# A change to a kernel

A Trainium2 kernel in raw Bass. Each change is traced through the code before it is run; then its result is given, and at the end why.

## The inputs

From the reference program:

~~~python
kernel_name = 'mk_early_fusion_d2_tok_img512_r4_9637b3'
~~~

The reference program's inputs, by name, type and shape:

~~~text
x: float32 [128, 64, 64, 3]
txt: float32 [128, 32, 128]
L0_tok_conv_w: float32 [16, 16, 15, 128]
L0_tok_conv_b: float32 [128]
L0_tok_gamma: float32 [128]
L0_tok_beta: float32 [128]
L0_tok_dense_w: float32 [128, 128]
L0_tok_dense_b: float32 [128]
L0_attn_W_in: float32 [256, 128]
L0_attn_W_x: float32 [120, 128]
L0_attn_W_dt: float32 [128, 24]
L0_attn_b_dt: float32 [128]
L0_attn_A_log: float32 [128, 48]
L0_attn_D_param: float32 [128]
L0_attn_W_out: float32 [128, 128]
L0_attn_gamma: float32 [128]
L0_attn_beta: float32 [128]
L0_ffn_router_w: float32 [128, 8]
L0_ffn_w1: float32 [8, 128, 512]
L0_ffn_b1: float32 [8, 512]
L0_ffn_w2: float32 [8, 512, 128]
L0_ffn_b2: float32 [8, 128]
L0_ffn_gamma: float32 [8, 128]
L0_ffn_beta: float32 [8, 128]
L1_attn_Wq: float32 [128, 128]
L1_attn_bq: float32 [128]
L1_attn_Wk: float32 [128, 128]
L1_attn_bk: float32 [128]
L1_attn_Wv: float32 [128, 128]
L1_attn_bv: float32 [128]
L1_attn_W1: float32 [128, 128]
L1_attn_b1: float32 [128]
L1_attn_W2: float32 [128, 128]
L1_attn_b2: float32 [128]
L1_ffn_W1: float32 [8, 128, 256]
L1_ffn_b1: float32 [8, 256]
L1_ffn_W2: float32 [8, 256, 128]
L1_ffn_b2: float32 [8, 128]
L1_ffn_Wg: float32 [128, 8]
L1_ffn_bg: float32 [8]
~~~

## The kernel

This version passes the check below. Parts that the changes do not touch are left out, as marked.

~~~python
from contextlib import ExitStack
import numpy as np
import concourse.bass as bass
# ... lines 4 to 9 stand in the diff
P = 128
B, L, D = 128, 48, 128
IMG_T, TXT_T = 16, 32
T = B * L
TILES = T // P
NG = T // 512
GT = 4
AG = T // 384
NS, DTR = 48, 24
E0, F0 = 8, 512
E1, F1 = 8, 256
KC = 9
KR = 108
TOPK = int(3 * np.log(L))
BIG = 3.0e38
# ... lines 25 to 30 stand in the diff
    out = {"ident": np.eye(P)}
    def rows(n):
        re = [(k, 0) for k in range(n // 2 + 1)]
        return re + [(k, 1) for k in range(1, n // 2)]
    def forward(n, pos, swap):
        m = np.zeros((len(pos), n))
        for r, (k, im) in enumerate(rows(n)):
            if swap and k in (0, n // 2):
                continue
            a = 2 * np.pi * k * pos / n
            m[:, r] = -np.sin(a) if im != swap else np.cos(a)
# ... lines 42 to 59 left out
    hold = np.zeros((L, 2 * L - 1))
# ... lines 61 to 81 left out
CONSTS = constants()
def after(eng, semaphore, n):
    eng.wait_ge(semaphore, n + HEAD)
class Own:
    def __init__(self, eng, semaphore, per_turn=0, spare=None):
        self.spare = spare
        self.eng, self.semaphore, self.per_turn, self.turn, self.n = eng, semaphore, per_turn, 0, 0
    def begin(self, turn):
        self.turn, self.n = turn, 0
    def done(self, ins):
        self.n += 1
        ins.then_inc(self.semaphore, 1)
    def wait(self):
        after(self.eng, self.semaphore, self.turn * self.per_turn + self.n)
    def link(self, ins):
        self.done(ins)
        self.wait()
    def hold(self):
        self.wait()
        self.eng.sem_inc(self.spare, 1)
    def end(self):
        assert self.n == self.per_turn, self.n
def build(nc, a, consts, out):
    root = ExitStack()
    def opener(ctx):
        def sb(name, shape, dt=F32):
# ... lines 108 to 114 stand in the diff
    def row_bcast(ap, n=P):
        return ap.partition_broadcast(n)
    with root:
        sb = opener(root)
        bank = [root.enter_context(nc.psum_tensor(f"bank{i}", [P, 512], F32)) for i in range(8)]
        cst = sb("cst", [P, CONSTS.shape[1]])
        def con(name):
            at, r, c = CONST_COLS[name]
# ... lines 123 to 130 stand in the diff
        moe(nc, a, locals(), first=False)
def front(nc, a, consts, g):
    bank, cst, ident, h_tok = g["bank"], g["cst"], g["ident"], g["h_tok"]
    opener, semaphores, head_start, row_bcast = g["opener"], g["semaphores"], g["head_start"], g["row_bcast"]
    with ExitStack() as ctx:
        sb = opener(ctx)
        h0T = sb("h0T", [P, T])
        w_inT = sb("w_inT", [P, 256])
        w_xT = sb("w_xT", [P, DTR + 2 * NS])
        w_dtT = sb("w_dtT", [DTR, P])
        w_outT = sb("w_outT", [P, P])
        ones_mean = sb("ones_mean", [P, P])
        ones = sb("ones", [P, P])
        embed(nc, a, consts, g, locals())
        gT = sb("gT", [P, T])
        selective_scan(nc, a, g, locals())
        scan_residual(nc, a, g, locals())
def embed(nc, a, consts, g, f):
# ... lines 149 to 155 stand in the diff
        img = [sb(f"img{i}", [P, 18, 198]) for i in range(2)]
        wsh = [sb(f"wsh{i}", [KR, KC, D]) for i in range(5)]
        wc = wsh[0]
        patch = sb("patch", [P, 4, 18 * 54])
        xT = sb("xT", [KR, KC, 4, P])
        txt = sb("txt", [P, 32, D])
        w_in = sb("w_in", [P, 2, P])
        w_x = sb("w_x", [DTR + 2 * NS, P])
        w_dt = sb("w_dt", [P, DTR])
        w_out = sb("w_out", [P, P])
        dense = sb("dense", [P, P])
        cols = sb("cols", [P, 4])
        cb = sb("cb", [P, D])
# ... lines 169 to 174 left out
        rs = sb("rs", [P, 4])
        mhalf = sb("mhalf", [P, 4])
        (s_img0, s_img1, s_w, s_wz, s_zero, s_txt, s_wsum, s_tr, s_ev, s_conv, s_y, s_var, s_rs, s_yn, s_ynT, s_ynTc,
         s_dense, s_h0, s_tt, s_tc, s_wt, s_wtc, s_dve, s_small, s_pl, s_cst, s_patch) = g["semaphores"](
# ... lines 179 to 186 left out
        def dense_of(pe, t):
            pe.wait_ge(s_yn, t + 1)
            for j in range(4):
                mm = pe.transpose(bank[4][:, j * P:(j + 1) * P], yn[:, j, :], ident)
            mm.then_inc(s_ynT, 1)
# ... lines 192 to 196 left out
        with nc.Block() as block:
            @block.sync
            def _(sp):
                sp.dma_start(cst[:], consts).then_inc(s_cst, 16)
                def load_image(t):
                    im = img[t % 2]
                    landed = (s_img0, s_img1)[t % 2]
                    if t >= 2:
                        sp.wait_ge(s_patch, 4 * (t - 1))
                    sp.dma_start(im[:, 1:17, 3:195], x_rows[P * t:P * (t + 1)]).then_inc(landed, 16)
                    for i in range(3):
                        src = x_img[32 * t:32 * (t + 1)]
                        sp.dma_start(im[i + 1::4, 0, 3:195], src[:, i, 15]).then_inc(landed, 16)
                        sp.dma_start(im[i::4, 17, 3:195], src[:, i + 1, 0]).then_inc(landed, 16)
                sp.wait_ge(s_zero, 2)
# ... lines 212 to 218 left out
            def _(act):
                for dst, src in ((w_in[:], a["L0_attn_W_in"].rearrange("(h e) d -> e h d", h=2)),
# ... lines 221 to 226 left out
                    act.dma_start(dst, src).then_inc(s_small, 16)
                act.wait_ge(s_small, 16 * 9)
                for n, (dst, src) in enumerate(((w_inT[:], bank[6][:, 0:256]), (w_xT[:], bank[6][:, 256:376]),
                                                (w_dtT[:], bank[7][0:DTR, 0:P]), (w_outT[:], bank[7][:, P:2 * P]))):
                    act.wait_ge(s_wt, 1)
                    nc.scalar.activation(dst, src, ACT.Copy).then_inc(s_wtc, 1)
                for q in range(8):
                    act.wait_ge(s_tt, q + 1)
                    nc.scalar.activation(
                        h0T[:].rearrange("p (b t) -> p b t", t=L)[:, 16 * q:16 * (q + 1), IMG_T:L],
                        bank[6 + q % 2][:].rearrange("p (b t) -> p b t", t=TXT_T), ACT.Copy).then_inc(s_tc, 1)
                for t in range(IT):
                    for k in range(KC):
                        act.wait_ge(s_tr, KC * t + k + 1)
                        if t >= 1 and k == 0:
                            act.wait_ge(s_conv, t)
                        nc.scalar.activation(xT[:, k], bank[(KC * t + k) % 2][0:KR].rearrange("p (j q) -> p j q", j=4),
                                             ACT.Copy).then_inc(s_ev, 1)
# ... lines 245 to 251 left out
            def _(pool):
# ... lines 253 to 255 left out
                for s, (du, dv) in enumerate(shifts):
                    for ul in range(2):
                        first = (ul - du) % 2
# ... lines 259 to 274 left out
            def _(pe):
# ... lines 276 to 283 left out
                for q in range(8):
# ... lines 285 to 288 left out
                    for c in range(4):
                        mm = pe.transpose(bank[6 + q % 2][:, c * P:(c + 1) * P], txt[:, 4 * q + c, :], ident)
                    mm.then_inc(s_tt, 1)
                for t in range(IT):
                    pe.wait_ge(s_patch, 4 * (t + 1))
                    for k in range(KC):
# ... lines 295 to 297 left out
                        for j in range(4):
                            mm = pe.transpose(bank[n % 2][0:KR, j * P:(j + 1) * P],
# ... lines 300 to 308 left out
                    for j in range(4):
                        for k in range(KC):
                            mm = pe.matmul(bank[3][:, j * P:(j + 1) * P], xT[:, k, j, :], wc[:, k, :],
# ... lines 312 to 315 left out
            def _(dve):
# ... lines 317 to 319 left out
                def link(ins):
                    own[0] += 1
                    ins.then_inc(s_dve, 1)
                    dve.wait_ge(s_dve, own[0])
# ... lines 324 to 372 left out
def selective_scan(nc, a, g, f):
    bank, cst, ident = g["bank"], g["cst"], g["ident"]
# ... lines 375 to 377 left out
    N = 384
    with ExitStack() as ctx:
        sb = g["opener"](ctx)
        xc, sq, ve, rs, xl = (sb(n, [P, N]) for n in ("xc", "sq", "sve", "srs", "sxl"))
# ... lines 382 to 389 left out
        mhalf = sb("mhalf2", [P, N])
# ... lines 391 to 397 left out
        dec, hh, acc, seg = (sb(n, [P, N]) for n in ("dec", "hh", "acc", "seg"))
        s_sw, s_a, s_scan, s_gen, s_gz, s_wt2, s_gb, s_gm = g["semaphores"](
            ctx, "s_sw", "s_a", "s_scan", "s_gen", "s_gz", "s_wt2", "s_gb", "s_gm")
# ... lines 401 to 408 left out
            def after(self, name):
                if self.head or self.names.index(name):
                    self.wait(name)
# ... lines 412 to 489 left out
        with nc.Block() as block:
# ... lines 491 to 526 left out
            def _(pe):
# ... lines 528 to 532 left out
                for j in range(2):
                    mm = pe.matmul(bank[1][:, j * P:(j + 1) * P], ones[0:NS, :], prod[:, j, :],
# ... lines 535 to 537 left out
                for n in range(NS // 4):
                    if n >= 4:
                        pe.wait_ge(s_gm, n - 3)
                    for j in range(4):
                        k = 4 * n + j
                        mm = pe.matmul(bank[4 + n % 4][:, j * P:(j + 1) * P],
# ... lines 544 to 661 left out
def scan_residual(nc, a, g, f):
    bank, cst, ident, h_tok = g["bank"], g["cst"], g["ident"], g["h_tok"]
    h0T, gT, w_outT = f["h0T"], f["gT"], f["w_outT"]
    with ExitStack() as ctx:
        sb = g["opener"](ctx)
        S = [P, GT, D]
# ... lines 668 to 670 left out
        xl = [sb(f"xl{k}", S) for k in range(2)]
# ... lines 672 to 674 left out
        rs = sb("rrs", [P, 2, GT])
        eps, mhalf = sb("reps", [P, GT]), sb("rmhalf", [P, GT])
        gam, bet = sb("rgam", [P, D]), sb("rbet", [P, D])
        sems = g["semaphores"](ctx, "r_stage", "r_tr", "r_y", "r_h", "r_var", "r_rs", "r_done", "r_own", "r_pool")
        s_stage, s_tr, s_y, s_h, s_var, s_rs, s_done, s_own, s_pool = sems
        s_p, s_c, s_spare = g["semaphores"](ctx, "r_params", "r_consts", "r_spare")
        with nc.Block() as block:
# ... lines 682 to 686 left out
            def _(pool):
                g["head_start"](pool, sems)
# ... lines 689 to 692 left out
                with pool.Fori(0, NG // 2) as i:
                    for k in range(2):
                        t = 2 * i + k
                        own.begin(t)
                        for r in range(2):
                            after(pool, s_var, 2 * t + r + 1)
                            own.link(nc.gpsimd.tensor_tensor(rs[:, r], mv[:, r, :, 1], eps[:], ALU.add))
                            nc.gpsimd.tensor_tensor(rs[:, r], rs[:, r], mhalf[:], ALU.pow).then_inc(s_rs, 1)
                        own.end()
            @block.scalar
            def _(act):
                with act.Fori(0, NG // 2) as i:
                    for k in range(2):
# ... lines 706 to 708 left out
                        act.sem_inc(s_spare, 1)
                        nc.scalar.activation(hs[k][:], h0T[:, bass.ds(t * 512, 512)], ACT.Copy)
                        nc.scalar.activation(gs[k][:], gT[:, bass.ds(t * 512, 512)], ACT.Copy).then_inc(s_stage, 1)
# ... lines 712 to 716 left out
            def _(pe):
                with pe.Fori(0, NG // 2) as i:
                    for k in range(2):
# ... lines 720 to 723 left out
                        for j in range(GT):
                            mm = pe.transpose(bank[k][:, j * P:(j + 1) * P], hs[k][:, j * P:(j + 1) * P], ident)
                        mm.then_inc(s_tr, 1)
                        for j in range(GT):
                            mm = pe.matmul(bank[2 + k][:, j * P:(j + 1) * P], gs[k][:, j * P:(j + 1) * P],
                                           w_outT[:], start=True, stop=True)
                        mm.then_inc(s_y, 1)
            @block.vector
            def _(dve):
                V = nc.vector
                own = Own(dve, s_own, 13, s_spare)
                def stats(x, r):
# ... lines 736 to 741 left out
                    i.then_inc(s_var, 1)
# ... lines 743 to 747 left out
                dve.wait_ge(s_p, 32)
                with dve.Fori(0, NG // 2) as i:
                    for k in range(2):
# ... lines 751 to 760 left out
                        dve.sem_inc(s_spare, 1)
# ... lines 762 to 773 left out
                        V.tensor_tensor(h_tok[:, bass.ds(t * GT, GT), :], xl[k][:], ht[k][:], ALU.add
                                        ).then_inc(s_done, 1)
                        own.end()
def moe(nc, a, g, first):
    bank, cst, ident, h_tok, out = g["bank"], g["cst"], g["ident"], g["h_tok"], g["out"]
    E, F, name = (E0, F0, "L0_ffn") if first else (E1, F1, "L1_ffn")
    FC = F // P
    pre = "m0_" if first else "m1_"
    out_g = out.rearrange("b t d -> (b t) d").rearrange("(c p) d -> p c d", p=P)
    with ExitStack() as ctx:
        sb0 = g["opener"](ctx)
        def sb(n, shape, dt=F32):
            return sb0(pre + n, shape, dt)
# ... lines 787 to 801 stand in the diff
        ex, wm = sb("ex", [P, GT, E]), sb("wm", [P, GT, E])
        den = sb("den", [P, GT, 1])
# ... lines 804 to 823 stand in the diff
                turn(2 * i + 1, 1, i, True)
            turn(NG - 2, 0, NG // 2 - 1, True)
            turn(NG - 1, 1, NG // 2 - 1, False)
        def tiles(ap):
            return ap.rearrange("p (j d) -> p j d", j=GT)
        with nc.Block() as block:
            @block.sync
            def _(sp):
                W1, B1, W2, B2 = (a[f"{name}_{n}"] for n in (("w1", "b1", "w2", "b2") if first
                                                             else ("W1", "b1", "W2", "b2")))
# ... lines 834 to 844 stand in the diff
                if not first:
                    with sp.Fori(0, NG // 2) as i:
                        for k in range(2):
                            t = 2 * i + k
                            after(sp, s_done, t + 1)
                            sp.dma_start(out_g[:, bass.ds(t * GT, GT), :], og[k][:]).then_inc(written[k], 16)
                    sp.wait_ge(s_o0, HEAD + 16 * (NG // 2))
# ... lines 852 to 902 stand in the diff
                            n = (t * E + e) * FC + c
# ... lines 904 to 921 stand in the diff
                copy_wT(0, 0)
                turns(act, turn)
            @block.tensor
            def _(pe):
# ... lines 926 to 946 stand in the diff
                    after(pe, s_done, t)
                    for j in range(GT):
                        mm = pe.matmul(bank[7][:, j * P:(j + 1) * P], wT[k][:, j * P:(j + 1) * P],
                                       bet[:] if first else b2[:], start=True, stop=True)
# ... lines 951 to 970 stand in the diff
                        hidden(t, k, e)
                        if e == 1:
# ... lines 973 to 997 stand in the diff
                    after(dve, s_done, t - 1)
                    own.link(V.tensor_scalar(hg[k][:], h_tok[:, bass.ds(t * GT, GT), :], 1.0, None, ALU.mult))
                    for j in range(GT):
                        i = V.bn_stats(st[:, j], hg[k][:, j])
                    own.done(i)
                    own.hold()
                    for j in range(GT):
                        i = V.bn_aggr(mv[:, j], st[:, j])
                    i.then_inc(s_var, 1)
                    after(dve, s_rs, t + 1)
                    after(dve, s_tr, t - 1)
                    for j in range(GT):
# ... lines 1010 to 1024 stand in the diff
                        i = V.max(m8[:, j], lgx[k][:, j])
                    own.link(i)
                    n = 2 if first else 1
                    own.done(V.tensor_copy(rl[:, :, 0:n], m8[:, :, 0:n]))
                    if first:
                        V.tensor_tensor(ex[:], lgx[k][:, :, 0:E], m8[:, :, 0:1].broadcast_to([P, GT, E]),
                                        ALU.subtract).then_inc(s_exin, 1)
                    own.hold()
                    for j in range(GT):
                        i = V.match_replace(rep[:, j], rl[:, j], lgx[k][:, j], BIG)
                    own.link(i)
                    if first:
                        after(dve, s_ex, t + 1)
                        own.link(V.scalar_tensor_tensor(wm[:], rep[:, :, 0:E], BIG, ex[:], ALU.is_equal, ALU.mult))
                        own.link(V.tensor_reduce(den[:, :, 0], wm[:], AX.X, ALU.add))
                        own.link(V.reciprocal(den[:], den[:]))
# ... lines 1041 to 1075 stand in the diff
                    for j in range(GT):
                        if e == 0:
                            i = V.tensor_scalar(acc[:, j], y[:, j], wg[k][:, j, e:e + 1], None, ALU.mult)
                        else:
                            i = V.scalar_tensor_tensor(acc[:, j], y[:, j], wg[k][:, j, e:e + 1], acc[:, j],
                                                       ALU.mult, ALU.add)
                    i.then_inc(s_yfree, 1)
                    after(dve, s_yfree, n + 1)
                def turn(t, k, pair, ahead):
                    exp_own.begin(t)
# ... lines 1086 to 1101 stand in the diff
                    if first:
                        V.tensor_tensor(h_tok[:, bass.ds(t * GT, GT), :], acc[:], hg[k][:], ALU.add
                                        ).then_inc(s_done, 1)
                    else:
                        after(dve, written[k], pair * 16)
# ... lines 1107 to 1112 stand in the diff
    bank, cst, con, ident, h_tok = g["bank"], g["cst"], g["con"], g["ident"], g["h_tok"]
    NT, NP, L2, W = 3, 4, 2 * L, 384
    with ExitStack() as ctx:
        sb0 = g["opener"](ctx)
        def sb(n, shape, dt=F32):
            return sb0("a_" + n, shape, dt)
        wqkv = sb("wqkv", [P, 4, D])
        bqkv = sb("bqkv", [L2, 4, D])
        w1, w2 = sb("w1", [P, D]), sb("w2", [P, D])
        b1, b2 = sb("b1", [P, 1]), sb("b2", [L2, D])
        hg = [sb(f"hg{k}", [P, NT, D]) for k in range(2)]
        xn = [sb(f"xn{k}", [P, NT, D]) for k in range(2)]
# ... lines 1125 to 1140 left out
        ve, rs = sb("ve", [P, NT]), sb("rs", [P, NT])
        eps, mhalf = sb("eps", [P, NT]), sb("mhalf", [P, NT])
        names = ("var pn rs xn tr xnT qkvb qkv qf kfb kf pq sf ps corr corrc exin ex wl wtr wlT wf wfc vf pv zf pz xsb xs "
                 "r1b r1 yb y ob o ot done den own").split()
        sems = g["semaphores"](ctx, *["a_" + n for n in names])
        (s_var, s_pn, s_rs, s_xn, s_tr, s_xnT, s_qkvb, s_qkv, s_qf, s_kfb, s_kf, s_pq, s_sf, s_ps, s_corr, s_corrc,
         s_exin, s_ex, s_wl, s_wtr, s_wlT, s_wf, s_wfc, s_vf, s_pv, s_zf, s_pz, s_xsb, s_xs, s_r1b, s_r1, s_yb, s_y,
         s_ob, s_o, s_ot, s_done, s_den, s_own) = sems
        s_p, s_c, s_spare = g["semaphores"](ctx, "a_params", "a_consts", "a_spare")
        n_loads = 11
# ... lines 1151 to 1160 left out
        def flat(ap):
            return ap.rearrange("p j d -> p (j d)")
        def pairs(ap):
            return ap.rearrange("p (j d) -> p j d", j=NP)
        with nc.Block() as block:
            @block.sync
            def _(sp):
                for j, n in enumerate("qkv"):
                    sp.dma_start(wqkv[:, j], a[f"L1_attn_W{n}"]).then_inc(s_p, 16)
                    sp.dma_start(bqkv[:, j], a[f"L1_attn_b{n}"].partition_broadcast(L2)).then_inc(s_p, 16)
                sp.dma_start(w1[:], a["L1_attn_W1"]).then_inc(s_p, 16)
                sp.dma_start(w2[:], a["L1_attn_W2"]).then_inc(s_p, 16)
                sp.dma_start(b1[:], a["L1_attn_b1"].rearrange("(d o) -> d o", o=1)).then_inc(s_p, 16)
                sp.dma_start(b2[:], a["L1_attn_b2"].partition_broadcast(L2)).then_inc(s_p, 16)
                sp.dma_start(wqkv[:, 3], g["consts"][:, 0:P]).then_inc(s_p, 16)
            @block.gpsimd
            def _(pool):
                g["head_start"](pool, sems)
                nc.gpsimd.memset(eps[:], 1e-5).then_inc(s_c, 1)
                nc.gpsimd.memset(mhalf[:], -0.5).then_inc(s_c, 1)
                nc.gpsimd.memset(rl[:], -BIG).then_inc(s_c, 1)
                nc.gpsimd.memset(bqkv[:, 3], 0.0).then_inc(s_c, 1)
                pool.wait_ge(s_c, 4)
                def norm(t, k):
                    after(pool, s_var, t + 1)
                    nc.gpsimd.tensor_tensor(ve[:], mv[:, :, 1], eps[:], ALU.add).then_inc(s_pn, 1)
                    after(pool, s_pn, t + 1)
                    nc.gpsimd.tensor_tensor(rs[:], ve[:], mhalf[:], ALU.pow).then_inc(s_rs, 1)
                turns(pool, norm, lambda t, k: None)
            @block.scalar
            def _(act):
                act.wait_ge(s_p, 16 * n_loads)
                A = nc.scalar.activation
                def first_half(t, k):
                    after(act, s_tr, t + 1)
                    A(xnT[k][:], bank[0][:, 0:W], ACT.Copy).then_inc(s_xnT, 1)
                    after(act, s_kfb, t + 1)
                    after(act, s_ps, t)
                    A(flat(kf[:]), bank[0][0:L2, :], ACT.Copy).then_inc(s_kf, 1)
                    after(act, s_corr, t + 1)
                    A(corr[k][:].rearrange("p b t -> p (b t)"), bank[2][:, 0:W], ACT.Copy).then_inc(s_corrc, 1)
                    after(act, s_exin, t + 1)
                    A(ew[:], ew[:], ACT.Exp).then_inc(s_ex, 1)
                def second_half(t, k):
                    after(act, s_wtr, t + 1)
                    A(flat(wlT[k][:]), bank[4][0:L2, :], ACT.Copy).then_inc(s_wlT, 1)
# ... lines 1207 to 1220 left out
            def _(pe):
# ... lines 1222 to 1224 left out
                def first_half(t, k):
                    after(pe, s_xn, t + 1)
                    after(pe, s_kf, t)
                    for j in range(NT):
                        mm = pe.transpose(bank[0][:, j * P:(j + 1) * P], xn[k][:, j], ident)
# ... lines 1230 to 1245 left out
                    for j in range(NP):
                        o = bank[2][:, j * L2:(j + 1) * L2]
                        pe.matmul(o, pq[:, j], con("idft_q"), start=True, stop=False)
                        mm = pe.matmul(o, ps[:, j], con("idft_s"), start=False, stop=True)
                    mm.then_inc(s_corr, 1)
                def second_half(t, k):
# ... lines 1252 to 1254 left out
                    for j in range(NP):
                        mm = pe.transpose(bank[4][0:L2, j * P:(j + 1) * P], wv[:, j], ident)
# ... lines 1257 to 1271 left out
                    for j in range(NP):
                        pe.matmul(bank[7][:, j * L2:(j + 1) * L2], qkv[k][:, 3, j], con("decT"), start=True,
                                  stop=False, skip_group_check=True)
                        for v in range(2):
                            o = bank[7][:, j * L2 + v * L:j * L2 + (v + 1) * L]
                            pe.matmul(o, pv[v][:, j], con("iext_v"), start=False, stop=False, skip_group_check=True)
                            mm = pe.matmul(o, pz[v][:, j], con("iext_s"), start=False, stop=(v == 1),
# ... lines 1279 to 1284 left out
                    for j in range(NP):
                        o = bank[5][0:L2, j * P:(j + 1) * P]
                        pe.matmul(o, r1[:, j * L2:(j + 1) * L2], w2[:], start=True, stop=False)
                        mm = pe.matmul(o, xs[:, j * L2:(j + 1) * L2], ident, start=False, stop=True)
                    mm.then_inc(s_yb, 1)
                    after(pe, s_y, t + 1)
                    for j in range(NP):
                        mm = pe.matmul(bank[6][:, j * L2:(j + 1) * L2], ysb[:, j], con("decT"), start=True, stop=True)
                    mm.then_inc(s_ob, 1)
                    after(pe, s_o, t + 1)
                    for j in range(NT):
                        mm = pe.transpose(bank[7][:, j * P:(j + 1) * P], oT[:, j * P:(j + 1) * P], ident)
# ... lines 1297 to 1384 left out
def kernel(**inputs):
# ... lines 1386 to 1396 left out
    consts = nc.dram_tensor("in_consts_dram", CONSTS.shape, F32, kind="ExternalInput").ap()
# ... lines 1398 to 1401 left out
~~~

## The check

Each version is built for the chip and then run in the instruction-level simulator with its race detector on. The run must end, and the outputs must be finite and agree with the reference within bounds. A version can fail by a data race, a semaphore race, a deadlock, NaN or inf, wrong values, a read of memory that it has not written, or a refusal by the build. The simulator fills memory that was never written with NaN and refuses most reads of bytes that still belong to an earlier tile. The race detector takes semaphore waits and drains, with what follows from them, as order. Queue order serves between TensorE's matmuls and transposes, except in the row-tile case below; on another engine it does not order a compute instruction's write after an earlier compute instruction's read, whatever the distance. It also counts as data races, when nothing orders them, two engines on one PSUM bank and 32-partition quadrant, reads included; two matmuls from different row tiles of one tiling mode into one bank and quadrant; and two Pool instructions in which different Q7 cores both read or both write the same 16 partitions, the cores being counted from each operand's start partition. A wait on an engine's compute instruction covers its earlier compute instructions. Most reads of SBUF or PSUM bytes last written under another tensor's name are refused, padding included.

## Change 1, to the kernel above

~~~diff
--- before.py
+++ after.py
@@ -4,6 +4,7 @@
 from concourse import mybir
 F32 = mybir.dt.float32
 I32 = mybir.dt.int32
+F16 = mybir.dt.float16
 ALU = mybir.AluOpType
 ACT = mybir.ActivationFunctionType
 AX = mybir.AxisListType
@@ -25,6 +26,7 @@
 FMAX = 3.4028234e38
 EXP_OVER = 88.72283
 HEAD = 64
+XS, WS = 16.0, 1024.0
 CONST_COLS = {}
 def constants():
     t = np.arange(L)
@@ -108,7 +110,12 @@
             return ctx.enter_context(nc.sbuf_tensor(name, shape, dt))
         return sb
     def semaphores(ctx, *names):
-        return [ctx.enter_context(nc.semaphore(n)) for n in names]
+        made = [nc.alloc_semaphore(n) for n in names]
+        def clear():
+            nc.clear_and_free_semaphores(made)
+            nc.all_engine_barrier()
+        ctx.callback(clear)
+        return made
     def head_start(pool, sems):
         for s in sems:
             pool.sem_inc(s, HEAD)
@@ -123,8 +130,8 @@
             return cst[0:r, at:at + c]
         ident = con("ident")
         h_tok = sb("h_tok", [P, TILES, D])
-        s_load = root.enter_context(nc.semaphore("s_load"))
-        s_out = root.enter_context(nc.semaphore("s_out"))
+        s_params = [root.enter_context(nc.semaphore(f"s_params{i}")) for i in range(2)]
+        s_written = [root.enter_context(nc.semaphore(f"s_written{i}")) for i in range(2)]
         front(nc, a, consts, locals())
         moe(nc, a, locals(), first=True)
         attention(nc, a, locals())
@@ -149,7 +156,6 @@
     bank, cst, ident = g["bank"], g["cst"], g["ident"]
     h0T, w_inT, w_xT, w_dtT, w_outT = f["h0T"], f["w_inT"], f["w_xT"], f["w_dtT"], f["w_outT"]
     ones_mean, ones = f["ones_mean"], f["ones"]
-    s_load = g["s_load"]
     with ExitStack() as ctx:
         sb = g["opener"](ctx)
         IT = 4
@@ -787,15 +793,24 @@
         S = [P, GT, D]
         w1 = sb("w1", [P, E, F])
         w2 = sb("w2", [P, E, FC, D])
+        w1h, w1l = sb("w1h", [P, E, F], F16), sb("w1l", [P, E, F], F16)
+        w2h, w2l = sb("w2h", [P, E, FC, D], F16), sb("w2l", [P, E, FC, D], F16)
+        rth, rtl = sb("rth", [P, E], F16), sb("rtl", [P, E], F16)
+        if first:
+            b2f, b2h, b2l = sb("b2f", [33, E, D]), sb("b2h", [33, E, D], F16), sb("b2l", [33, E, D], F16)
+            b2p = sb("b2p", [33, E, D], F16)
+            xs_row = sb("xs_row", [33, P], F16)
+            id16 = sb("id16", [P, P], F16)
         b1r, b1 = sb("b1r", [E * FC, P]), sb("b1", [P, E * FC])
-        b2 = sb("b2", [P, E, D]) if first else sb("b2", [E, D])
+        b2 = None if first else sb("b2", [E, D])
         router = sb("router", [P, E])
         gam = sb("gam", [P, E, D]) if first else None
         bet = sb("bet", [E, D]) if first else sb("bg", [P, E])
         xf = [sb(f"xf{k}", S) for k in range(2)]
         hg = [sb(f"hg{k}", S) for k in range(2)]
-        xfT = [sb(f"xfT{k}", [P, 512]) for k in range(2)]
-        hid = [sb(f"hid{k}", [P, FC, 512]) for k in range(2)]
+        xTh, xTl = ([sb(f"xT{p}{k}", [P, 512], F16) for k in range(2)] for p in "hl")
+        hf = [sb(f"hf{k}", [P, FC, 512]) for k in range(2)]
+        hh, hl = ([sb(f"h{p}{k}", [P, FC, 512], F16) for k in range(2)] for p in "hl")
         lgx = [sb(f"lgx{k}", [P, GT, 16]) for k in range(2)]
         m8, rl = sb("m8", [P, GT, 8]), sb("rl", [P, GT, 8])
         rep = sb("rep", [P, GT, 16])
@@ -804,20 +819,37 @@
         wg = [sb(f"wg{k}", [P, GT, E]) for k in range(2)]
         wT = [sb(f"wT{k}", [E, 512]) for k in range(2)]
         st, mv, rs, ve = sb("st", [P, GT, 6]), sb("mv", [P, GT, 2]), sb("rs", [P, GT]), sb("ve", [P, GT])
-        yx = [sb(f"yx{k}", S) for k in range(2)]
+        z = sb("z", S)
         st2, mv2 = sb("st2", [P, 2, GT, 6]), sb("mv2", [P, 2, GT, 2])
         ve2, rs2 = sb("ve2", [P, 2, GT]), sb("rs2", [P, 2, GT])
         og = None if first else [sb(f"og{k}", S) for k in range(2)]
         eps, eps2, mhalf = sb("eps", [P, GT]), sb("eps2", [P, GT]), sb("mhalf", [P, GT])
         acc = sb("acc", S)
-        names = "var rs xf tr xfT logit lg exin ex wg wtr wT hid relu y yfree var2 pow2 rs2 bias done dn de pn".split()
+        names = ("var rs xf tr xTh xTl logit lg exin ex wg wtr wT hid hf hh hlv hlp y yfree var2 pow2 rs2 bias done dn de "
+                 "pn").split()
         sems = g["semaphores"](ctx, *[pre + n for n in names])
-        (s_var, s_rs, s_xf, s_tr, s_xfT, s_logit, s_lg, s_exin, s_ex, s_wg, s_wtr, s_wT, s_hid, s_relu, s_y, s_yfree,
-         s_var2, s_pow2, s_rs2, s_bias, s_done, s_dn, s_de, s_pn) = sems
-        s_p, s_c, s_spare, s_o0, s_o1, s_b1 = g["semaphores"](
-            ctx, *[pre + n for n in ("params", "consts", "spare", "out0", "out1", "b1_turned")])
+        (s_var, s_rs, s_xf, s_tr, s_xTh, s_xTl, s_logit, s_lg, s_exin, s_ex, s_wg, s_wtr, s_wT, s_hid, s_hf, s_hh,
+         s_hlv, s_hlp, s_y, s_yfree, s_var2, s_pow2, s_rs2, s_bias, s_done, s_dn, s_de, s_pn) = sems
+        s_o0, s_o1 = g["s_written"]
+        s_p = g["s_params"][0 if first else 1]
+        s_c, s_spare, s_b1, s_high, s_low = g["semaphores"](
+            ctx, *[pre + n for n in ("consts", "spare", "b1_turned", "high", "low")])
+        HB = (0, 1, 2, 6)
+        NV = FC // 2
+        split = [(router, rth, rtl), (w1, w1h, w1l), (w2, w2h, w2l)]
+        if first:
+            split += [(b2f, b2h, b2l)]
         written = (s_o0, s_o1)
-        n_loads = 7 if first else 6
+        n_loads = 8 if first else 6
+        n_c = 9 if first else 6
+        n_low = len(split) + (1 if first else 0)
+        def flat(x):
+            return x[:] if len(x.shape) == 2 else x[:].rearrange(
+                "p e d -> p (e d)" if len(x.shape) == 3 else "p e c d -> p (e c d)")
+        def n_bank(e, c):
+            return (e * FC + c) % 4
+        def pairs_of(xh, xl, yh, yl):
+            return ((xh, yh), (xh, yl), (xl, yh))
         def turns(eng, turn):
             with eng.Fori(0, NG // 2 - 1) as i:
                 turn(2 * i, 0, i, True)
@@ -834,11 +866,13 @@
                 loads = [(router[:], a["L0_ffn_router_w"] if first else a["L1_ffn_Wg"]),
                          (w1[:], W1.rearrange("e d f -> d e f")),
                          (w2[:].rearrange("q e c d -> q (e c) d"), W2.rearrange("e (c q) d -> q (e c) d", q=P)),
-                         (b2[:], B2.partition_broadcast(P) if first else B2)]
+                         ]
                 if first:
+                    sp.wait_ge(s_c, 1)
+                    loads += [(b2f[r:r + 1], B2.unsqueeze(0)) for r in (0, 32)]
                     loads += [(gam[:], a["L0_ffn_gamma"].partition_broadcast(P)), (bet[:], a["L0_ffn_beta"])]
                 else:
-                    loads += [(bet[:], a["L1_ffn_bg"].partition_broadcast(P))]
+                    loads += [(b2[:], B2), (bet[:], a["L1_ffn_bg"].partition_broadcast(P))]
                 for dst, src in loads:
                     sp.dma_start(dst, src).then_inc(s_p, 16)
                 sp.dma_start(b1r[:], B1.rearrange("e (c q) -> (e c) q", q=P)).then_inc(s_p, 16)
@@ -852,51 +886,61 @@
                     sp.wait_ge(s_o1, HEAD + 16 * (NG // 2))
             @block.gpsimd
             def _(pool):
-                g["head_start"](pool, sems + [s_o0, s_o1])
+                if first:
+                    nc.gpsimd.memset(b2f[:], 0.0).then_inc(s_c, 1)
+                    nc.gpsimd.memset(b2p[:], 0.0).then_inc(s_c, 1)
+                    nc.gpsimd.memset(xs_row[:], XS).then_inc(s_c, 1)
+                g["head_start"](pool, sems + ([] if first else [s_o0, s_o1]))
                 nc.gpsimd.memset(eps[:], 1e-5).then_inc(s_c, 1)
-                nc.gpsimd.memset(eps2[:], 1e-6).then_inc(s_c, 1)
+                nc.gpsimd.memset(eps2[:], 1e-6 * (XS * WS) ** 2).then_inc(s_c, 1)
                 nc.gpsimd.memset(mhalf[:], -0.5).then_inc(s_c, 1)
                 for x in lgx:
                     nc.gpsimd.memset(x[:], -BIG).then_inc(s_c, 1)
                 nc.gpsimd.memset(rl[:], -BIG).then_inc(s_c, 1)
-                pool.wait_ge(s_c, 6)
+                pool.wait_ge(s_c, n_c)
                 def norm(t):
                     after(pool, s_var, t + 1)
                     nc.gpsimd.tensor_tensor(ve[:], mv[:, :, 1], eps[:], ALU.add).then_inc(s_pn, 1)
                     after(pool, s_pn, t + 1)
                     nc.gpsimd.tensor_tensor(rs[:], ve[:], mhalf[:], ALU.pow).then_inc(s_rs, 1)
+                def scales(t, k, e):
+                    n, q = t * E + e, e % 2
+                    if e == 0:
+                        after(pool, s_wg, t + 1)
+                    after(pool, s_var2, n + 1)
+                    nc.gpsimd.tensor_tensor(ve2[:, q], mv2[:, q, :, 1], eps2[:], ALU.add).then_inc(s_pow2, 1)
+                    after(pool, s_pow2, 2 * n + 1)
+                    nc.gpsimd.tensor_tensor(ve2[:, q], ve2[:, q], mhalf[:], ALU.pow).then_inc(s_pow2, 1)
+                    after(pool, s_pow2, 2 * n + 2)
+                    nc.gpsimd.tensor_tensor(rs2[:, q], ve2[:, q], wg[k][:, :, e], ALU.mult).then_inc(s_rs2, 1)
                 def turn(t, k, pair, ahead):
                     for e in range(E):
                         if e == 2 and ahead:
                             norm(t + 1)
-                        if first:
-                            n = t * E + e
-                            q = e % 2
-                            if e == 0:
-                                after(pool, s_wg, t + 1)
-                            after(pool, s_var2, n + 1)
-                            nc.gpsimd.tensor_tensor(ve2[:, q], mv2[:, q, :, 1], eps2[:], ALU.add).then_inc(s_pow2, 1)
-                            after(pool, s_pow2, 2 * n + 1)
-                            nc.gpsimd.tensor_tensor(ve2[:, q], ve2[:, q], mhalf[:], ALU.pow).then_inc(s_pow2, 1)
-                            after(pool, s_pow2, 2 * n + 2)
-                            nc.gpsimd.tensor_tensor(rs2[:, q], ve2[:, q], wg[k][:, :, e], ALU.mult).then_inc(s_rs2, 1)
+                        for c in range(NV, FC):
+                            after(pool, s_hh, (t * E + e) * FC + c + 1)
+                            nc.gpsimd.tensor_tensor(hl[e % 2][:, c], hf[e % 2][:, c], hh[e % 2][:, c], ALU.subtract
+                                                    ).then_inc(s_hlp, 1)
+                        if first and e >= 1:
+                            scales(t, k, e - 1)
+                    if first:
+                        scales(t, k, E - 1)
                 norm(0)
                 turns(pool, turn)
             @block.scalar
             def _(act):
                 act.wait_ge(s_p, 16 * n_loads)
-                def copy_xfT(t, k):
+                def copy_xT(t, k):
                     after(act, s_tr, t + 1)
-                    after(act, s_hid, (t - 1) * E * FC)
-                    after(act, s_logit, t - 1)
-                    nc.scalar.activation(xfT[k][:], bank[5][:], ACT.Copy).then_inc(s_xfT, 1)
+                    after(act, s_y, (t - 1) * E)
+                    nc.scalar.activation(xTh[k][:], bank[5][:], ACT.Copy, scale=XS).then_inc(s_xTh, 1)
                 def exp_gates(t):
                     after(act, s_exin, t + 1)
                     nc.scalar.activation(ex[:], ex[:], ACT.Exp).then_inc(s_ex, 1)
                 def copy_wT(t, k):
                     after(act, s_wtr, t + 1)
                     after(act, s_bias, t - 1)
-                    nc.scalar.activation(wT[k][:], bank[6][0:E, :], ACT.Copy).then_inc(s_wT, 1)
+                    nc.scalar.activation(wT[k][:], bank[5][0:E, :], ACT.Copy).then_inc(s_wT, 1)
                 def turn(t, k, pair, ahead):
                     for e in range(E):
                         for c in range(FC):
@@ -904,18 +948,24 @@
                             after(act, s_hid, n + 1)
                             if c == 0:
                                 after(act, s_y, t * E + e - 1)
-                            nc.scalar.activation(hid[e % 2][:, c], bank[c % 2][:], ACT.Relu,
-                                                 bias=b1[:, e * FC + c:e * FC + c + 1]).then_inc(s_relu, 1)
+                            for dst, done in ((hf, s_hf), (hh, s_hh)):
+                                nc.scalar.activation(dst[e % 2][:, c], bank[HB[n_bank(e, c)]][:], ACT.Relu,
+                                                     bias=b1[:, e * FC + c:e * FC + c + 1], scale=1.0 / WS
+                                                     ).then_inc(done, 1)
                         if ahead:
                             if e == 3:
-                                copy_xfT(t + 1, 1 - k)
+                                copy_xT(t + 1, 1 - k)
                             if e == 5 and first:
                                 exp_gates(t + 1)
                             if e == 6:
                                 copy_wT(t + 1, 1 - k)
+                for n, (x, hi, lo) in enumerate(split):
+                    nc.scalar.activation(flat(hi), flat(x), ACT.Copy, scale=WS).then_inc(s_high, 1)
+                if not first:
+                    nc.scalar.activation(b2[:], b2[:], ACT.Copy, scale=XS * WS).then_inc(s_high, 1)
                 act.wait_ge(s_b1, 1)
-                nc.scalar.activation(b1[:], bank[2][:, 0:E * FC], ACT.Copy).then_inc(s_b1, 1)
-                copy_xfT(0, 0)
+                nc.scalar.activation(b1[:], bank[2][:, 0:E * FC], ACT.Copy, scale=XS).then_inc(s_b1, 1)
+                copy_xT(0, 0)
                 act.wait_ge(s_b1, 2)
                 if first:
                     exp_gates(0)
@@ -926,21 +976,23 @@
                 pe.wait_ge(s_p, 16 * n_loads)
                 def turn_tokens(t, k):
                     after(pe, s_xf, t + 1)
-                    after(pe, s_xfT, t)
+                    after(pe, s_wT, t)
                     for j in range(GT):
                         mm = pe.transpose(bank[5][:, j * P:(j + 1) * P], xf[k][:, j], ident)
                     mm.then_inc(s_tr, 1)
+                def tile_of(x, j):
+                    return x[:, j * P:(j + 1) * P]
                 def logits(t, k):
-                    after(pe, s_xfT, t + 1)
-                    after(pe, s_wT, t)
-                    for j in range(GT):
-                        mm = pe.matmul(bank[6][:, j * E:(j + 1) * E], xfT[k][:, j * P:(j + 1) * P], router[:],
-                                       start=True, stop=True)
+                    after(pe, s_xTl, t + 1)
+                    for j in range(GT):
+                        parts = pairs_of(tile_of(xTh[k], j), tile_of(xTl[k], j), rth[:], rtl[:])
+                        for n, (x, y) in enumerate(parts):
+                            mm = pe.matmul(bank[5][:, j * E:(j + 1) * E], x, y, start=(n == 0), stop=(n == 2))
                     mm.then_inc(s_logit, 1)
                 def turn_weights(t, k):
                     after(pe, s_wg, t + 1)
                     for j in range(GT):
-                        mm = pe.transpose(bank[6][0:E, j * P:(j + 1) * P], wg[k][:, j], ident)
+                        mm = pe.transpose(bank[5][0:E, j * P:(j + 1) * P], wg[k][:, j], ident)
                     mm.then_inc(s_wtr, 1)
                 def bias(t, k):
                     after(pe, s_wT, t + 1)
@@ -951,20 +1003,30 @@
                     mm.then_inc(s_bias, 1)
                 def hidden(t, k, e):
                     if e == 0:
-                        after(pe, s_xfT, t + 1)
+                        after(pe, s_xTl, t + 1)
                     for c in range(FC):
                         n = (t * E + e) * FC + c
-                        after(pe, s_relu, n - 1)
-                        pe.matmul(bank[c % 2][:], w1[:, e, c * P:(c + 1) * P], xfT[k][:], start=True, stop=True
-                                  ).then_inc(s_hid, 1)
-                def output(t, e):
-                    after(pe, s_relu, (t * E + e + 1) * FC)
+                        after(pe, s_hh, n - 3)
+                        w = slice(c * P, (c + 1) * P)
+                        for i, (x, y) in enumerate(pairs_of(w1h[:, e, w], w1l[:, e, w], xTh[k][:], xTl[k][:])):
+                            mm = pe.matmul(bank[HB[n_bank(e, c)]][:], x, y, start=(i == 0), stop=(i == 2))
+                        mm.then_inc(s_hid, 1)
+                def output(t, k, e):
+                    q = e % 2
+                    after(pe, s_hh, (t * E + e + 1) * FC)
+                    after(pe, s_hlv, (t * E + e + 1) * NV)
+                    after(pe, s_hlp, (t * E + e + 1) * (FC - NV))
                     after(pe, s_yfree, t * E + e - 1)
                     for j in range(GT):
+                        parts = []
                         for c in range(FC):
-                            mm = pe.matmul(bank[3 + e % 2][:, j * P:(j + 1) * P],
-                                           hid[e % 2][:, c, j * P:(j + 1) * P], w2[:, e, c, :],
-                                           start=(c == 0), stop=(c == FC - 1))
+                            parts += pairs_of(tile_of(hh[q][:, c], j), tile_of(hl[q][:, c], j), w2h[:, e, c],
+                                              w2l[:, e, c])
+                        if first:
+                            parts += [(tile_of(xTh[k], j), id16[:]), (tile_of(xTl[k], j), id16[:]),
+                                      (xs_row[:], b2p[:, e])]
+                        for n, (x, y) in enumerate(parts):
+                            mm = pe.matmul(tile_of(bank[3 + q], j), x, y, start=(n == 0), stop=(n == len(parts) - 1))
                     mm.then_inc(s_y, 1)
                 def turn(t, k, pair, ahead):
                     for e in range(E):
@@ -973,25 +1035,39 @@
                             bias(t, k)
                         if e == 3 and ahead:
                             turn_tokens(t + 1, 1 - k)
+                        if e == 5 and ahead:
+                            logits(t + 1, 1 - k)
                         if e == 6 and ahead:
                             turn_weights(t + 1, 1 - k)
                         if e >= 1:
-                            output(t, e - 1)
-                        if e == 3 and ahead:
-                            logits(t + 1, 1 - k)
-                    output(t, E - 1)
+                            output(t, k, e - 1)
+                    output(t, k, E - 1)
+                pe.wait_ge(s_low, n_low)
+                if not first:
+                    pe.wait_ge(s_high, len(split) + 1)
+                else:
+                    pe.wait_ge(s_c, n_c)
                 pe.transpose(bank[2][:, 0:E * FC], b1r[:], ident[0:E * FC, 0:E * FC]).then_inc(s_b1, 1)
                 turn_tokens(0, 0)
                 logits(0, 0)
+                pe.wait_ge(s_b1, 2)
                 turn_weights(0, 0)
                 turns(pe, turn)
             @block.vector
             def _(dve):
                 V = nc.vector
                 dve.wait_ge(s_p, 16 * n_loads)
-                dve.wait_ge(s_c, 6)
+                dve.wait_ge(s_c, n_c)
+                for n, (x, hi, lo) in enumerate(split):
+                    dve.wait_ge(s_high, n + 1)
+                    V.scalar_tensor_tensor(flat(lo), flat(x), WS, flat(hi), ALU.mult, ALU.subtract).then_inc(s_low, 1)
+                if first:
+                    dve.wait_ge(s_low, len(split))
+                    V.tensor_copy(b2p[0:1], b2h[0:1])
+                    V.tensor_copy(b2p[32:33], b2l[32:33])
+                    V.tensor_scalar(id16[:], ident, WS, None, ALU.mult).then_inc(s_low, 1)
                 norm_own = Own(dve, s_dn, 8 if first else 5, s_spare)
-                exp_own = Own(dve, s_de, (5 * E - 1 if first else 0) + 1, s_spare)
+                exp_own = Own(dve, s_de, (2 * E if first else 0) + 1, s_spare)
                 def norm(t, k):
                     own = norm_own
                     own.begin(t)
@@ -1010,15 +1086,21 @@
                         i = V.tensor_scalar(xf[k][:, j], hg[k][:, j], mv[:, j, 0:1], rs[:, j:j + 1],
                                             ALU.subtract, ALU.mult)
                     i.then_inc(s_xf, 1)
+                def low_tokens(t, k):
+                    after(dve, s_xTh, t + 1)
+                    after(dve, s_y, (t - 1) * E)
+                    V.scalar_tensor_tensor(xTl[k][:], bank[5][:], XS, xTh[k][:], ALU.mult, ALU.subtract
+                                           ).then_inc(s_xTl, 1)
                 def route(t, k):
                     own = norm_own
                     after(dve, s_logit, t + 1)
-                    lb = bank[6][:, 0:GT * E].rearrange("p (j e) -> p j e", j=GT)
+                    lb = bank[5][:, 0:GT * E].rearrange("p (j e) -> p j e", j=GT)
                     if first:
-                        V.tensor_copy(lgx[k][:, :, 0:E], lb).then_inc(s_lg, 1)
+                        V.tensor_scalar(lgx[k][:, :, 0:E], lb, 1.0 / (XS * WS), None, ALU.mult).then_inc(s_lg, 1)
                     else:
-                        V.tensor_tensor(lgx[k][:, :, 0:E], lb, bet[:].unsqueeze(1).broadcast_to([P, GT, E]),
-                                        ALU.add).then_inc(s_lg, 1)
+                        V.scalar_tensor_tensor(lgx[k][:, :, 0:E], lb, 1.0 / (XS * WS),
+                                               bet[:].unsqueeze(1).broadcast_to([P, GT, E]), ALU.mult, ALU.add
+                                               ).then_inc(s_lg, 1)
                     after(dve, s_lg, t + 1)
                     dve.sem_inc(s_spare, 1)
                     for j in range(GT):
@@ -1041,35 +1123,41 @@
                         V.tensor_tensor(wg[k][:], wm[:], den[:].broadcast_to([P, GT, E]), ALU.mult
                                         ).then_inc(s_wg, 1)
                     else:
-                        V.tensor_scalar(wg[k][:], rep[:, :, 0:E], BIG, None, ALU.is_equal).then_inc(s_wg, 1)
+                        V.tensor_scalar(wg[k][:], rep[:, :, 0:E], BIG, 1.0 / (XS * WS), ALU.is_equal, ALU.mult
+                                        ).then_inc(s_wg, 1)
                     own.end()
-                def taken(t, k, e):
-                    own, q, n = exp_own, e % 2, t * E + e
+                def lows(t, e):
+                    for c in range(NV):
+                        after(dve, s_hh, (t * E + e) * FC + c + 1)
+                        V.tensor_tensor(hl[e % 2][:, c], hf[e % 2][:, c], hh[e % 2][:, c], ALU.subtract
+                                        ).then_inc(s_hlv, 1)
+                def moments(t, e):
+                    q, n = e % 2, t * E + e
+                    y = tiles(bank[3 + q][:])
                     after(dve, s_y, n + 1)
-                    V.tensor_tensor(yx[q][:], tiles(bank[3 + q][:]), b2[:, e].unsqueeze(1).broadcast_to(S), ALU.add
-                                    ).then_inc(s_yfree, 1)
-                    after(dve, s_yfree, n + 1)
-                    own.link(V.tensor_tensor(yx[q][:], yx[q][:], xf[k][:], ALU.add))
-                    for j in range(GT):
-                        i = V.bn_stats(st2[:, q, j], yx[q][:, j])
-                    own.done(i)
-                    own.hold()
+                    for j in range(GT):
+                        i = V.bn_stats(st2[:, q, j], y[:, j])
+                    exp_own.done(i)
+                    exp_own.hold()
                     for j in range(GT):
                         i = V.bn_aggr(mv2[:, q, j], st2[:, q, j])
                     i.then_inc(s_var2, 1)
                 def weighed(t, e):
-                    own, q = exp_own, e % 2
-                    after(dve, s_rs2, t * E + e + 1)
-                    for j in range(GT):
-                        i = V.tensor_scalar(yx[q][:, j], yx[q][:, j], mv2[:, q, j, 0:1], rs2[:, q, j:j + 1],
-                                            ALU.subtract, ALU.mult)
-                    own.link(i)
-                    ge = gam[:, e].unsqueeze(1).broadcast_to(S)
-                    if e == 0:
-                        own.link(V.tensor_tensor(acc[:], yx[q][:], ge, ALU.mult))
-                    else:
-                        own.link(V.tensor_tensor(yx[q][:], yx[q][:], ge, ALU.mult))
-                        own.link(V.tensor_tensor(acc[:], acc[:], yx[q][:], ALU.add))
+                    q, n = e % 2, t * E + e
+                    y = tiles(bank[3 + q][:])
+                    after(dve, s_rs2, n + 1)
+                    for j in range(GT):
+                        i = V.scalar_tensor_tensor(z[:, j], y[:, j], mv2[:, q, j, 0:1], gam[:, e], ALU.subtract,
+                                                   ALU.mult)
+                    i.then_inc(s_yfree, 1)
+                    after(dve, s_yfree, n + 1)
+                    for j in range(GT):
+                        if e == 0:
+                            i = V.tensor_scalar(acc[:, j], z[:, j], rs2[:, q, j:j + 1], None, ALU.mult)
+                        else:
+                            i = V.scalar_tensor_tensor(acc[:, j], z[:, j], rs2[:, q, j:j + 1], acc[:, j], ALU.mult,
+                                                       ALU.add)
+                    exp_own.link(i)
                 def chosen(t, k, e):
                     n, y = t * E + e, tiles(bank[3 + e % 2][:])
                     after(dve, s_y, n + 1)
@@ -1086,16 +1174,24 @@
                     for e in range(E):
                         if e == 2 and ahead:
                             norm(t + 1, 1 - k)
+                        if e == 4 and ahead:
+                            low_tokens(t + 1, 1 - k)
+                        lows(t, e)
+                        if first:
+                            if e >= 1:
+                                moments(t, e - 1)
+                            if e >= 2:
+                                weighed(t, e - 2)
+                        elif e >= 1:
+                            chosen(t, k, e - 1)
                         if e == 5 and ahead:
                             route(t + 1, 1 - k)
-                        if first:
-                            taken(t, k, e)
-                            if e >= 1:
-                                weighed(t, e - 1)
-                        else:
-                            chosen(t, k, e)
                     if first:
+                        moments(t, E - 1)
+                        weighed(t, E - 2)
                         weighed(t, E - 1)
+                    else:
+                        chosen(t, k, E - 1)
                     after(dve, s_bias, t + 1)
                     exp_own.link(V.tensor_tensor(acc[:], acc[:], tiles(bank[7][:]), ALU.add))
                     exp_own.end()
@@ -1107,6 +1203,7 @@
                         V.tensor_tensor(og[k][:], acc[:], hg[k][:], ALU.add).then_inc(s_done, 1)
                     after(dve, s_done, t + 1)
                 norm(0, 0)
+                low_tokens(0, 0)
                 route(0, 0)
                 turns(dve, turn)
 def attention(nc, a, g):
~~~

### Trace

1. Hunks in order.
- `F16`, `XS, WS = 16, 1024`: new names.
- `semaphores`: `alloc_semaphore`, then a callback that clears, frees and runs a barrier.
- Root: `s_params`, `s_written` replace `s_load`, `s_out`; `embed` drops its alias.
- `moe` buffers: fp16 splits of w1, w2, router and b2; `b2p`, `xs_row`, `id16`, `xTh/xTl`, `hf/hh/hl`, `z`; `yx`, `xfT`, `hid` leave. New semaphores and counts `n_loads`, `n_c`, `n_low`.
- SP: b2f rows 0 and 32 are loaded after `s_c` 1.
- Pool: three memsets, scaled `eps2`, half of the `hl` work, `scales`.
- ACT: splits, scaled copies, two Relu outputs.
- PE: three-term fp16 matmuls, hidden banks 0, 1, 2, 6; bank 5 holds token transposes, logits and weight transposes.
- DVE: low parts, `low_tokens`, `moments`, `weighed` from PSUM, new turn order.

2. Space in the first MoE, KiB per partition: w1, w2 32; their halves 32; b2 group 10; gam 4; xf, hg 8; xT 4; hf 16; hh, hl 16; wT 4; z, acc 4; small ones about 4. That is about 134, plus h_tok 24 and cst, whose width is not printed. There is ample room below 208.

3. Setup counts. The first MoE loads router, w1, w2, two b2f rows, gam, bet, b1r = 8; the second loads router, w1, w2, b2, bg, b1r = 6. Memsets: 3+3+2+1 = 9, or 6. `n_low` is 4+1 = 5, or 3. In the second, `s_high` reaches 3+1 = 4, as PE waits. All agree.

4. Are all 33 rows of b2 defined? `memset(b2f[:], 0.0)` increments `s_c` first and SP waits for 1, so the row DMAs follow it. ACT and DVE split all 33 rows. DVE waits `s_low` 4 before copying b2h row 0 and b2l row 32 into the zeroed `b2p`; its `id16` write then raises `s_low` to 5, which covers both copies, and PE waits for 5. `xs_row` is closed by `pe.wait_ge(s_c, n_c)`. The K=33 matmul starts at partition 0, as do the others in its group, so it adds no second row tile.

5. Head starts. `s_high`, `s_low`, `s_b1`, `s_c` are outside `sems` and waited without HEAD. The written pair gets HEAD in the second MoE only, the one that uses it. DVE waits `s_c` at its full count, behind the Pool head start; PE inherits that through `s_low`.

6. Scales. Hidden PSUM is 16·1024·h; Relu with scale 1/1024 and b1·16 gives 16·h. Output is 16·1024·y; the residual is 16·x·1024, and b2 is 16·(1024·b2). `eps2` carries (XS·WS)². Normalisation removes the scale. In the second MoE `wg` carries 1/(XS·WS) and b2 is multiplied back by XS·WS for the bias matmul. Logits are divided on DVE. Only low·low terms are dropped, of order 2^-22. Scaled values should sit well inside fp16 range for ordinary weights.

7. Bank 5 in sequence: PE transposes xf (`s_tr`), ACT reads (`s_xTh`), DVE reads (`s_xTl`), PE logits, DVE `route` (`s_logit` to `s_wg`), PE turns weights, ACT copies (`s_wT`). The next transpose for t+1 waits `s_wT` at t+1. Each party waits for the one before, so no two engines meet there.

8. Hidden banks. Matmul n waits `s_hh` n-3, so n-4, the last user of that bank, has been read twice by ACT. E·FC is 32 or 16, multiples of 4, so rotation survives turns. Does bank 2 collide with the b1 turn? PE waits `s_b1` 2 before `turn_weights(0, 0)`, after ACT has read it.

9. `hf/hh/hl` reuse. At c=0 ACT waits `s_y` at tE+e-1, hence output e-2. That output waited `s_hh`, `s_hlv` and `s_hlp`, so the DVE and Pool reads are also past. `hl` is written only after the new `hh`, inheriting that wait. At t=1, e=0 in the first MoE: s_y 7, index 6 finished. `hlv` and `hlp` advance 2 and 2 per expert, or 1 and 1 when FC=2.

10. xT reuse: both writers wait `s_y` (t-1)E, so at t=2 all 8 outputs of turn 0 are done, including the residual reads.

11. `st2`, `mv2`, `rs2`, with parity q. `moments(e)` runs in trip e+1; `weighed(e-2)` ran in trip e, having waited `s_rs2`, which follows `bn_aggr`. Its z reads of mv2 close with `after(dve, s_yfree, n + 1)`. Its rs2 reads close with `exp_own.link(i)`, before the `s_var2` increment that lets Pool overwrite rs2. Pool's ve2 rewrite is covered by the same round trip. z and acc are also covered by the link.
Per turn 8 `done` + 8 `link` + 1 = 17 = 2E+1. In the second it is 1.

12. Output banks: PE output e waits `s_yfree` tE+e-1, so `weighed(e-2)` is past; `moments(e-2)` precedes it on DVE. `scalar_tensor_tensor` there takes one PSUM tensor, an SBUF pointer scalar and SBUF gam: legal, since the Trainium skill's PSUM page allows VectorE one PSUM tensor input.

13. Does dropping the xf read from DVE open a hole? xf is now read by PE alone, and `norm` waits `s_tr` t-1. `wg[k]`: chosen(t,0) waits `s_y`, and PE had waited `s_wg` in `turn_weights` before that output.

14. Deadlock, first MoE, middle turn. Output(e-1) needs lows(e-1) and weighed(e-3), both in DVE trip e-1; that trip needs output(e-2), earlier on PE. weighed(e-3) needs Pool scales(e-3), in Pool trip e-2 after lows(e-2), and moments(e-3), in DVE trip e-2. `low_tokens` at e=4 needs `copy_xT` after Relu 3, which needs `turn_tokens` in PE trip 3; that needs norm in DVE trip 2. `route` at e=5 comes after moments(4), which needs output(4); PE issues logits before output(4), and logits needs only `low_tokens` of trip 4. `exp_gates` after Relu 5 needs route; Relu 6 then goes on. `turn_weights` in PE trip 6 needs route, which needs output(4) only. No cycle.

15. Tail and second MoE. After the loop moments(7), weighed(6), weighed(7) meet Pool's final `scales(t, k, E - 1)`. Bias(t+1) at e=1 waits `s_done` from turn t, whose needs are all earlier on PE. The second replaces moments and weighed by `chosen(e-1)`; the same chain is shorter. The last turn, ahead False, skips the prefetch on every engine alike.

16. Prologue: ACT splits with no wait on PE; DVE follows `s_high`; PE follows `s_low`. ACT then meets `s_b1` 1, `s_tr` 1, `s_b1` 2 in the order in which PE raises them. It ends.

17. Clearing semaphores. The callback runs after `with nc.Block()` has closed, and a barrier follows it. Waits inside the blocks take up the DMA totals printed. The closing code of the block is not printed; nothing printed shows an unfinished wait.

18. Weighing. No fault was found. The riskiest new access is the rewrite of `st2/mv2/rs2` under two experts in flight; `exp_own.link(i)` with `after(dve, s_rs2, n + 1)` closes it. What remains is the unseen callback behaviour and a builder rule on mixed fp32/fp16 operands. The version is expected to pass.

Verdict before the run: it passes the check (chance of passing: 77 in 100).

### Result

The version passed the check.

## Why change 1 passed

A near version failed with a semaphore race:

~~~text
SemaphoreRace: SP (I-829) increments semaphore 104:s_sw from 0 to 16 but is not ordered after Pool (I-825), which cleared it: on hardware the increment may land before that and be discarded.
~~~

From that version to this one:

~~~diff
--- before.py
+++ after.py
@@ -112,5 +112,8 @@
     def semaphores(ctx, *names):
         made = [nc.alloc_semaphore(n) for n in names]
-        ctx.callback(nc.clear_and_free_semaphores, made)
+        def clear():
+            nc.clear_and_free_semaphores(made)
+            nc.all_engine_barrier()
+        ctx.callback(clear)
         return made
     def head_start(pool, sems):
~~~

The weakest place is the hand-over of semaphores between phases. `semaphores` now takes them with `nc.alloc_semaphore`, and the callback returns them when the phase's `ExitStack` closes, so a later phase may get the same numbers.

The message of the near version shows the clear running on Pool (I-825). There the callback was only `ctx.callback(nc.clear_and_free_semaphores, made)`. SP (I-829) then raised `104:s_sw` from 0 to 16 with nothing ordering it after that clear. `s_sw` is allocated in `selective_scan`; it likely took a number that `embed` had just freed, since `embed` closes before it.

The rule comes from the message: an increment must be ordered after the clear of its semaphore, because on hardware it "may land before that and be discarded". The architecture page of the Trainium skill agrees that engines run their own streams and synchronise only through semaphores.

This version puts `nc.all_engine_barrier()` directly after `nc.clear_and_free_semaphores(made)`. No engine, SP included, enters the next phase before Pool has cleared. The same callback serves every phase that calls `semaphores`. The loss of an increment on a chip was not run.

The trace in hindsight. The forecast was right, but the deciding line is only brushed in step 17: "a barrier follows it". The step asks whether waits inside the block are finished, not whether the next phase's first increment follows the clear. Step 18 names `st2/mv2/rs2` as the riskiest place instead.

Step 14 is false in "route, which needs output(4) only": `route` also waits `s_logit`, and in the first MoE `s_ex`. Both come from work issued before `turn_weights`, so no cycle follows.

Step 16 is false in "in the order in which PE raises them": PE raises `s_b1` to 1 and `s_tr`; ACT itself raises `s_b1` to 2 with its `b1` copy.

Step 17 rested on the unprinted block close. The result settles that doubt and step 18's on mixed operands, for build and simulator.

To carry over. When a change frees semaphores between phases so that their numbers can be reused, check that an all-engine barrier or an equal order stands between the clear and the first increment by any other engine in the next phase.
